# Order of the second value projection and the last mixing chunk in the tensor engine's software pipeline

A Trainium2 kernel in raw Bass, reviewed for correctness before it was run.

## The reference

~~~python
import numpy as np
import jax
import jax.numpy as jnp
def _softmax(x, axis=-1):
    return jax.nn.softmax(x, axis=axis)
def _gelu(x):
    return jax.nn.gelu(x, approximate=True)
def _silu(x):
    return jax.nn.silu(x)
def _sigmoid(x):
    return jax.nn.sigmoid(x)
def _layernorm(x, axis=-1, eps=1e-05):
    m = jnp.mean(x, axis=axis, keepdims=True)
    v = jnp.var(x, axis=axis, keepdims=True)
    return (x - m) / jnp.sqrt(v + eps)
def _scatter_add(tgt, idx, src, axis=0):
    return tgt.at[idx].add(src)
def _segment_sum(src, seg, n):
    return jax.ops.segment_sum(src, seg, n)
kernel_name = 'mk_conv_seq_d1_conv_nchw256_r2_398f8d'
def setup_inputs(seed: int=0):
    np.random.seed(seed)
    _w = jnp.asarray
    def _rec_inputs():
        import jax
        import jax.numpy as jnp
        _gk = jax.random.key(seed)
        x = -0.0002928 + 1 * jax.random.normal(jax.random.fold_in(_gk, 1), (4, 128, 32, 32), jnp.float32)
        return x
    x = _rec_inputs()
    def _L0_conv_setup():
        import jax, jax.numpy as jnp
        import numpy as np
        EPS = 1e-05
        N_GROUPS = 4
        key = jax.random.key(seed)
        ks = jax.random.split(key, 4)
        B, C, H, W = (4, 128, 32, 32)
        x = jax.random.normal(ks[0], (B, C, H, W), dtype=jnp.float32)
        gn_gamma = jnp.ones((C,), dtype=jnp.float32)
        gn_beta = jnp.zeros((C,), dtype=jnp.float32)
        w_qkv = jax.random.normal(ks[1], (3 * C, C), dtype=jnp.float32) / np.sqrt(C)
        b_qkv = jnp.zeros((3 * C,), dtype=jnp.float32)
        w_out = jax.random.normal(ks[2], (C, C), dtype=jnp.float32) / np.sqrt(C)
        b_out = jnp.zeros((C,), dtype=jnp.float32)
        return {'x': x, 'gn_gamma': gn_gamma, 'gn_beta': gn_beta, 'w_qkv': w_qkv, 'b_qkv': b_qkv, 'w_out': w_out, 'b_out': b_out}
    _L0_conv_all = _L0_conv_setup()
    _L0_conv_in = {k: v for k, v in _L0_conv_all.items() if k in ('gn_gamma', 'gn_beta', 'w_qkv', 'b_qkv', 'w_out', 'b_out')}
    del _L0_conv_all
    return {'x': x, 'L0_conv_gn_gamma': _L0_conv_in['gn_gamma'], 'L0_conv_gn_beta': _L0_conv_in['gn_beta'], 'L0_conv_w_qkv': _L0_conv_in['w_qkv'], 'L0_conv_b_qkv': _L0_conv_in['b_qkv'], 'L0_conv_w_out': _L0_conv_in['w_out'], 'L0_conv_b_out': _L0_conv_in['b_out']}
def reference(x, L0_conv_gn_gamma, L0_conv_gn_beta, L0_conv_w_qkv, L0_conv_b_qkv, L0_conv_w_out, L0_conv_b_out):
    import jax
    import jax.numpy as jnp
    def _L0_conv_ref(x, gn_gamma, gn_beta, w_qkv, b_qkv, w_out, b_out):
        import jax, jax.numpy as jnp
        import numpy as np
        EPS = 1e-05
        N_GROUPS = 4
        B, C, H, W = x.shape
        N = H * W
        xg = x.reshape(B, N_GROUPS, C // N_GROUPS, H, W)
        mu = xg.mean(axis=(2, 3, 4), keepdims=True)
        var = xg.var(axis=(2, 3, 4), keepdims=True)
        y = ((xg - mu) * jax.lax.rsqrt(var + EPS)).reshape(B, C, H, W)
        y = y * gn_gamma[None, :, None, None] + gn_beta[None, :, None, None]
        qkv = jnp.einsum('bchw,dc->bdhw', y, w_qkv) + b_qkv[None, :, None, None]
        q, k, v = jnp.split(qkv, 3, axis=1)
        q = q.reshape(B, C, N).transpose(0, 2, 1)
        k = k.reshape(B, C, N)
        v = v.reshape(B, C, N).transpose(0, 2, 1)
        scores = jnp.einsum('bnc,bcm->bnm', q, k) * C ** (-0.5)
        w = jax.nn.softmax(scores, axis=-1)
        a = jnp.einsum('bnm,bmc->bnc', w, v)
        a = a.transpose(0, 2, 1).reshape(B, C, H, W)
        out = jnp.einsum('bchw,dc->bdhw', a, w_out) + b_out[None, :, None, None]
        return x + out
    def _gn(v, G=32, eps=1e-05):
        B_, C_, H_, W_ = v.shape
        g = v.reshape(B_, G, C_ // G, H_, W_)
        m = jnp.mean(g, axis=(2, 3, 4), keepdims=True)
        s = jnp.var(g, axis=(2, 3, 4), keepdims=True)
        return ((g - m) / jnp.sqrt(s + eps)).reshape(v.shape)
    def _ln_c(v, eps=1e-06):
        m = jnp.mean(v, axis=1, keepdims=True)
        s = jnp.var(v, axis=1, keepdims=True)
        return (v - m) / jnp.sqrt(s + eps)
    def _ln_t(v, eps=1e-05):
        m = jnp.mean(v, axis=-1, keepdims=True)
        s = jnp.var(v, axis=-1, keepdims=True)
        return (v - m) / jnp.sqrt(s + eps)
    def _to_tokens(v):
        B_, C_, H_, W_ = v.shape
        return v.reshape(B_, C_, H_ * W_).transpose(0, 2, 1)
    def _from_tokens(t, like):
        B_, C_, H_, W_ = like.shape
        return t.transpose(0, 2, 1).reshape(B_, C_, H_, W_)
    x = _L0_conv_ref(x, L0_conv_gn_gamma, L0_conv_gn_beta, L0_conv_w_qkv, L0_conv_b_qkv, L0_conv_w_out, L0_conv_b_out)
    return x
_drawn_inputs = setup_inputs
def setup_inputs(seed=0):
    import zlib
    import numpy as np
    out = dict(_drawn_inputs(seed))
    spreads = {'L0_conv_gn_gamma': (1.0, 0.2),
     'L0_conv_gn_beta': (0.0, 0.1),
     'L0_conv_b_qkv': (0.0, 0.1),
     'L0_conv_b_out': (0.0, 0.1)}
    factors = {}
    for name, (base, spread) in spreads.items():
        noise = np.random.default_rng([zlib.crc32(name.encode()), seed]).standard_normal(out[name].shape)
        drawn = base * np.exp(spread * noise) if base else spread * noise
        out[name] = jnp.asarray(drawn.astype(out[name].dtype))
    for name, factor in factors.items():
        out[name] = (out[name] * factor).astype(out[name].dtype)
    return out
~~~

## The kernel before

This version passed the check below.

~~~python
import concourse.bass as bass
from concourse import mybir
from contextlib import ExitStack
def attention_kernel(nc, x, vectors, weights, out):
    fp32 = mybir.dt.float32
    fp32r = mybir.dt.float32r
    ALU = mybir.AluOpType
    ACT = mybir.ActivationFunctionType
    AX = mybir.AxisListType
    BATCHES, C, H, W = x.shape
    N = H * W
    GROUPS = 4
    CG = C // GROUPS
    EPS = 1e-5
    SCALE = float(C) ** -0.5
    HALF = 512
    HALVES = N // HALF
    BLOCKS = N // 128
    QB = HALF // 128
    KB = HALF // 128
    PAIR = BLOCKS // QB
    PJ = 6
    K0, Q0, K1, Q1, VA, VB = range(PJ)
    RING = 4
    x_v = x.rearrange("b c h w -> b c (h w)")
    out_v = out.rearrange("b c h w -> b c (h w)")
    ctx = ExitStack()
    with ctx:
        def sb(name, shape, dt=fp32):
            return ctx.enter_context(nc.sbuf_tensor(name, shape, dt))
        def ps(name, shape):
            return ctx.enter_context(nc.psum_tensor(name, shape, fp32))
        def sem(name):
            return ctx.enter_context(nc.semaphore(name))
        xs = sb("xs", [C, BATCHES * N])
        vecs = sb("vecs", [C, 6])
        GAMMA, BETA, BQ, BK, BV, BOUT = (vecs[:, i:i + 1] for i in range(6))
        ws = sb("ws", [128, 4, C])
        WQ_T, WK_T, WV, WOUT_T = (ws[:, i, :] for i in range(4))
        blank = sb("blank", [128, 128])
        ident = sb("ident", [128, 128])
        group_mean = sb("group_mean", [128, 128])
        minus_mean = sb("minus_mean", [128, 128])
        minus_half = sb("minus_half", [128, BATCHES])
        centring = sb("centring", [128, 128])
        wq_hi, wq_lo = sb("wq_hi", [C, C], fp32r), sb("wq_lo", [C, C], fp32r)
        wk_hi, wk_lo = sb("wk_hi", [C, C], fp32r), sb("wk_lo", [C, C], fp32r)
        wv_out = sb("wv_out", [C, C])
        bq_scaled = sb("bq_scaled", [C, 1])
        out_bias = sb("out_bias", [C, 1])
        stats = sb("stats", [C, BATCHES * HALVES, 6])
        mean_var = sb("mean_var", [C, BATCHES, 2])
        spread = sb("spread", [C, BATCHES])
        var_eps = sb("var_eps", [C, BATCHES])
        rstd = sb("rstd", [C, BATCHES])
        norm_a = sb("norm_a", [C, BATCHES])
        norm_b = sb("norm_b", [C, BATCHES])
        y = sb("y", [C, N])
        y_hi, y_lo = sb("y_hi", [C, N], fp32r), sb("y_lo", [C, N], fp32r)
        y_keys = sb("y_keys", [C, N])
        q_hi, q_lo = sb("q_hi", [C, N], fp32r), sb("q_lo", [C, N], fp32r)
        k_hi, k_lo = sb("k_hi", [C, 2 * N], fp32r), sb("k_lo", [C, 2 * N], fp32r)
        v_hi, v_lo = sb("v_hi", [128, N], fp32r), sb("v_lo", [128, N], fp32r)
        neg_max = sb("neg_max", [128, BLOCKS])
        row_sum = sb("row_sum", [128, BLOCKS])
        inv_sum = sb("inv_sum", [128, BLOCKS])
        probs = sb("probs", [128, RING, N])
        pt_hi = sb("pt_hi", [128, 2, BLOCKS, HALF], fp32r)
        pt_lo = sb("pt_lo", [128, 2, BLOCKS, HALF], fp32r)
        result = sb("result", [C, 2, HALF])
        scores = ps("scores", [128, 2, N])
        turned = ps("turned", [128, 2, HALF])
        mixed = ps("mixed", [C, HALF])
        projected = ps("projected", [128, HALF])
        FIRST_BANK = (projected, mixed, turned[:, 0, :], turned[:, 1, :])
        DEV, MINUS_MEAN, VARIANCE = 0, 8, 16
        s_x = [sem(f"x_loaded{b}") for b in range(BATCHES)]
        s_x0_right = sem("right_half_of_first_x_loaded")
        s_x1_right = sem("right_half_of_second_x_loaded")
        s_w = sem("weights_loaded")
        s_vecs = sem("vectors_loaded")
        s_blank = sem("blank_made")
        s_const = sem("constants_made")
        s_step = sem("dve_step")
        s_means = sem("channel_means_ready")
        s_gmean = sem("group_means_ready")
        s_spread = sem("channel_spreads_ready")
        s_gvar = sem("group_variances_ready")
        s_var_eps = sem("variance_eps_ready")
        s_rstd = sem("rstd_ready")
        s_norm = sem("norm_ready")
        s_w_hi = sem("weight_heads_ready")
        s_w_lo = sem("weight_tails_ready")
        s_wv = sem("folded_weights_ready")
        s_wv_out = sem("folded_weights_taken")
        s_y = sem("y_ready")
        s_y_0a = sem("first_y_left_half_ready")
        s_y_0b = sem("first_y_right_half_ready")
        s_y_hi_0 = sem("first_y_head_half_ready")
        s_y_lo_0a = sem("first_y_tail_left_half_ready")
        s_y_lo_0b = sem("first_y_tail_right_half_ready")
        s_y_hi = sem("y_head_ready")
        s_y_lo = sem("y_tail_ready")
        s_y_keys = sem("y_keys_ready")
        s_pj = sem("projected_ready")
        s_pj_hi = sem("projection_head_ready")
        s_pj_lo = sem("projection_tail_ready")
        s_scores = sem("scores_ready")
        s_max = sem("max_ready")
        s_exp = sem("exp_ready")
        s_inv = sem("inv_sum_ready")
        s_probs = sem("probs_normalised")
        s_turned = sem("probs_turned")
        s_pt_hi = sem("turned_head_ready")
        s_pt_lo = sem("turned_tail_ready")
        s_mixed = sem("mixed_chunk_done")
        s_result = sem("result_ready")
        s_stored = [sem("stored_even"), sem("stored_odd")]
        s_pool = sem("pool_go")
        block_ctx = ctx.enter_context(nc.Block())
        def wait(eng, s, value):
            if isinstance(value, int) and value <= 0:
                return
            eng.wait_ge(s, value)
        @block_ctx.sync
        def _(sp):
            sp.dma_start(xs[:, 0:HALF], x_v[0, :, 0:HALF]).then_inc(s_x[0], 16)
            sp.dma_start(ws[:, :, :], weights.rearrange("p (t c) -> p t c", t=4)).then_inc(s_w, 16)
            for h in range(HALVES):
                half = slice(h * HALF, (h + 1) * HALF)
                sp.dma_start(xs[:, N + h * HALF:N + (h + 1) * HALF],
                             x_v[1, :, half]).then_inc((s_x[1], s_x1_right)[h], 16)
            for b in range(2, BATCHES):
                sp.dma_start(xs[:, b * N:(b + 1) * N], x_v[b]).then_inc(s_x[b], 16)
            def store(b, g):
                sp.wait_ge(s_result, PAIR_GROUPS * b + g + 1)
                sp.dma_start(out_v[b, :, g * HALF:(g + 1) * HALF] if isinstance(b, int) else
                             out_v[bass.ds(b, 1), :, g * HALF:(g + 1) * HALF].rearrange("b c n -> (b c) n"),
                             result[:, g, :]).then_inc(s_stored[g], 16)
            with sp.Fori(0, BATCHES) as b:
                for g in range(PAIR_GROUPS):
                    store(b, g)
            for g in range(PAIR_GROUPS):
                sp.wait_ge(s_stored[g], 16 * BATCHES)
        @block_ctx.gpsimd
        def _(pool):
            pool.memset(ident[:, :], 0.0).then_inc(s_const, 1)
            pool.memset(group_mean[:, :], 0.0).then_inc(s_const, 1)
            pool.memset(minus_half[:, :], -0.5).then_inc(s_const, 1)
            pool.wait_ge(s_const, 3)
            pool.affine_select(out=ident[:, :], in_=ident[:, :], compare_op=ALU.not_equal, fill=1.0,
                               base=0, pattern=[[-1, 128]], channel_multiplier=1).then_inc(s_const, 1)
            for g in range(GROUPS):
                pool.wait_ge(s_const, 4 + g)
                pool.memset(group_mean[g * CG:(g + 1) * CG, g * CG:(g + 1) * CG], 1.0 / CG).then_inc(s_const, 1)
            pool.wait_ge(s_const, 4 + GROUPS)
            pool.tensor_tensor(centring[:, :], ident[:, :], group_mean[:, :], ALU.subtract).then_inc(s_const, 1)
            pool.tensor_scalar(minus_mean[:, :], group_mean[:, :], -1.0, None, ALU.mult).then_inc(s_const, 1)
            def rstd_of(lo, hi, n):
                pool.wait_ge(s_var_eps, n)
                pool.tensor_tensor(rstd[:, lo:hi], var_eps[:, lo:hi], minus_half[:, lo:hi],
                                   ALU.pow).then_inc(s_rstd, 1)
            def normalised_second():
                pool.wait_ge(s_norm, 2)
                pool.wait_ge(s_y_lo_0a, 1)
                pool.wait_ge(s_y_lo_0b, 1)
                pool.wait_ge(s_y_keys, 1)
                pool.tensor_scalar(y[:, :], xs[:, N:2 * N], norm_a[:, 1:2], norm_b[:, 1:2],
                                   ALU.mult, ALU.add).then_inc(s_y, 1)
            def y_tail(c, h):
                half = slice(h * HALF, (h + 1) * HALF)
                pool.wait_ge(s_y, c)
                pool.wait_ge(s_y_hi, c)
                pool.tensor_tensor(y_lo[:, half], y[:, half], y_hi[:, half].bitcast(fp32),
                                   ALU.subtract).then_inc(s_y_lo, 1)
            def normalise(b, i):
                pool.wait_ge(s_inv, BLOCKS * b + i + 1)
                pool.sem_inc(s_pool, 1)
                pool.tensor_scalar(probs[:, i % RING, :], probs[:, i % RING, :], inv_sum[:, i:i + 1], 1.0,
                                   ALU.mult, ALU.mult).then_inc(s_probs, 1)
            rstd_of(0, 1, 1)
            right = slice(HALF, N)
            pool.wait_ge(s_norm, 1)
            pool.tensor_scalar(y[:, right], xs[:, right], norm_a[:, 0:1], norm_b[:, 0:1],
                               ALU.mult, ALU.add).then_inc(s_y_0b, 1)
            pool.wait_ge(s_y_0b, 1)
            pool.wait_ge(s_y_hi_0, 2)
            pool.tensor_tensor(y_lo[:, right], y[:, right], y_hi[:, right].bitcast(fp32),
                               ALU.subtract).then_inc(s_y_lo_0b, 1)
            rstd_of(1, 2, 2)
            normalise(0, 0)
            normalise(0, 1)
            normalised_second()
            def steps(b, lo, hi, last=False, first=False):
                for i in range(lo, hi):
                    if i == 3 and not first:
                        y_tail(b + 1, 0)
                    if i + 2 < BLOCKS:
                        normalise(b, i + 2)
                    elif not last:
                        normalise(b + 1, i + 2 - BLOCKS)
                    if first and i == 1:
                        y_tail(1, 0)
                        y_tail(1, 1)
                    if first and i == 2:
                        rstd_of(2, BATCHES, 3)
                    if not first and i == 3:
                        y_tail(b + 1, 1)
            steps(0, 0, QB, first=True)
            with pool.Fori(0, BATCHES - 1) as b:
                steps(b, QB, BLOCKS)
                steps(b + 1, 0, QB)
            steps(BATCHES - 1, QB, BLOCKS, last=True)
        @block_ctx.scalar
        def _(act):
            act.dma_start(xs[:, HALF:N], x_v[0, :, HALF:N]).then_inc(s_x0_right, 16)
            act.dma_start(vecs[:, :], vectors).then_inc(s_vecs, 16)
            def y_head(c):
                act.wait_ge(s_y, c)
                act.wait_ge(s_pj, PJ * c - PJ + Q1 + 1)
                act.activation(y_hi[:, :], y[:, :], ACT.Copy).then_inc(s_y_hi, 1)
            def keep_y(c):
                if isinstance(c, int):
                    act.wait_ge(s_y_0a, 1)
                    act.wait_ge(s_y_0b, 1)
                else:
                    act.wait_ge(s_y, c)
                if not isinstance(c, int) or c >= 1:
                    act.wait_ge(s_pj, PJ * c)
                act.activation(y_keys[:, :], y[:, :], ACT.Copy).then_inc(s_y_keys, 1)
            def projection_head(c, p, bank=projected):
                act.wait_ge(s_pj, PJ * c + p + 1)
                bank = bank[:, 0:HALF]
                if p in (K0, K1):
                    half = bass.ds(c % 2 * N + (p - K0) // 2 * HALF, HALF)
                    act.activation(k_hi[:, half], bank, ACT.Identity, bias=BK).then_inc(s_pj_hi, 1)
                elif p in (Q0, Q1):
                    half = bass.ds((p - Q0) // 2 * HALF, HALF)
                    act.activation(q_hi[:, half], bank, ACT.Identity,
                                   bias=bq_scaled[:, :]).then_inc(s_pj_hi, 1)
                else:
                    half = bass.ds((p - VA) * HALF, HALF)
                    act.activation(v_hi[:, half], bank, ACT.Copy).then_inc(s_pj_hi, 1)
            def exponentials(b, i):
                act.wait_ge(s_max, BLOCKS * b + i + 1)
                wait(act, s_turned, 2 * (BLOCKS * b + i - RING + 1))
                act.activation(probs[:, i % RING, :], scores[:, i % 2, :], ACT.Exp,
                               bias=neg_max[:, i:i + 1], accum_out=row_sum[:, i:i + 1]).then_inc(s_exp, 1)
            def turned_heads(b, i):
                g = i // QB
                if i % QB == 0:
                    wait(act, s_mixed, QB * (PAIR_GROUPS * b + g - 1))
                for j in range(2):
                    act.wait_ge(s_turned, 2 * (BLOCKS * b + i) + j + 1)
                    act.activation(pt_hi[:, g, j * KB:(j + 1) * KB, i % QB * 128:(i % QB + 1) * 128],
                                   turned[:, j, :].rearrange("p (k n) -> p k n", k=KB),
                                   ACT.Copy).then_inc(s_pt_hi, 1)
            act.wait_ge(s_w, 16)
            act.activation(wq_hi[:, :], WQ_T, ACT.Copy, scale=SCALE).then_inc(s_w_hi, 1)
            act.activation(wk_hi[:, :], WK_T, ACT.Copy).then_inc(s_w_hi, 1)
            act.wait_ge(s_norm, 1)
            for h in range(HALVES):
                half = slice(h * HALF, (h + 1) * HALF)
                act.activation(y_hi[:, half], xs[:, half], ACT.Identity, scale=norm_a[:, 0:1],
                               bias=norm_b[:, 0:1]).then_inc(s_y_hi_0, 1)
            act.wait_ge(s_w_lo, 3)
            for p in (K0, Q0, K1, Q1):
                projection_head(0, p, FIRST_BANK[p])
            keep_y(0)
            exponentials(0, 0)
            exponentials(0, 1)
            def steps(b, lo, hi, last=False, first=False):
                for i in range(lo, hi):
                    if i == 4:
                        projection_head(b, VB)
                    if i in (5, 6) and not last:
                        projection_head(b + 1, {5: Q0, 6: K1}[i])
                    turned_heads(b, i)
                    if i == 2:
                        projection_head(b, VA)
                    if i in (4, 7) and not last:
                        projection_head(b + 1, {4: K0, 7: Q1}[i])
                    if i + 2 < BLOCKS:
                        exponentials(b, i + 2)
                    elif not last:
                        exponentials(b + 1, i + 2 - BLOCKS)
                    if i == (1 if first else 2):
                        y_head(b + 1)
                    if i == 4 and not last:
                        keep_y(b + 1)
            steps(0, 0, QB, first=True)
            with act.Fori(0, BATCHES - 1) as b:
                steps(b, QB, BLOCKS)
                steps(b + 1, 0, QB)
            steps(BATCHES - 1, QB, BLOCKS, last=True)
        @block_ctx.vector
        def _(dve):
            steps_done = [0]
            def step(ins):
                steps_done[0] += 1
                ins.then_inc(s_step, 1)
            def own_steps():
                dve.wait_ge(s_step, steps_done[0])
            def half_stats(b, h):
                if b > 1:
                    dve.wait_ge(s_x[b], 16)
                else:
                    dve.wait_ge((s_x[b], (s_x0_right, s_x1_right)[b])[h], 16)
                step(dve.bn_stats(stats[:, b * HALVES + h, :],
                                  xs[:, b * N + h * HALF:b * N + (h + 1) * HALF]))
            def channel_stats(lo, hi):
                own_steps()
                for b in range(lo, hi):
                    mm = dve.bn_aggr(mean_var[:, b, :], stats[:, b * HALVES:(b + 1) * HALVES, :]
                                     .rearrange("p a k -> p (a k)"))
                    mm.then_inc(s_means, 1)
            def channel_spreads(lo, hi, matmuls, sums):
                dve.wait_ge(s_gmean, matmuls)
                for b in range(lo, hi):
                    deviation = sums[:, DEV + b:DEV + b + 1]
                    mm = dve.scalar_tensor_tensor(out=spread[:, b:b + 1], in0=deviation, scalar=deviation,
                                                  in1=mean_var[:, b, 1:2], op0=ALU.mult, op1=ALU.add)
                    mm.then_inc(s_spread, 1)
            def variances(lo, hi, n, sums):
                dve.wait_ge(s_gvar, n)
                dve.tensor_scalar(var_eps[:, lo:hi], sums[:, VARIANCE + lo:VARIANCE + hi], EPS, None,
                                  ALU.add).then_inc(s_var_eps, 1)
            def coefficients(lo, hi, n, minus_means):
                dve.wait_ge(s_rstd, n)
                dve.wait_ge(s_gmean, 2 * n)
                step(dve.tensor_scalar(norm_a[:, lo:hi], rstd[:, lo:hi], GAMMA, None, ALU.mult))
                own_steps()
                for b in range(lo, hi):
                    mm = dve.scalar_tensor_tensor(out=norm_b[:, b:b + 1], in0=minus_means[:, MINUS_MEAN + b:MINUS_MEAN + b + 1], scalar=norm_a[:, b:b + 1],
                                                  in1=BETA, op0=ALU.mult, op1=ALU.add)
                    if b == hi - 1:
                        mm.then_inc(s_norm, 1)
                    else:
                        step(mm)
            def normalised(c, source):
                dve.wait_ge(s_y_lo, HALVES * (c - 1))
                dve.wait_ge(s_y_keys, c)
                dve.tensor_scalar(y[:, :], xs[:, bass.ds(source * N, N)], norm_a[:, bass.ds(source, 1)],
                                  norm_b[:, bass.ds(source, 1)], ALU.mult, ALU.add).then_inc(s_y, 1)
            def projection_tail(c, p, bank=projected):
                dve.wait_ge(s_pj_hi, PJ * c + p + 1)
                bank = bank[:, 0:HALF]
                if p in (K0, K1):
                    half = bass.ds(c % 2 * N + (p - K0) // 2 * HALF, HALF)
                    dve.scalar_tensor_tensor(out=k_lo[:, half], in0=bank, scalar=BK,
                                             in1=k_hi[:, half].bitcast(fp32), op0=ALU.add,
                                             op1=ALU.subtract).then_inc(s_pj_lo, 1)
                elif p in (Q0, Q1):
                    half = bass.ds((p - Q0) // 2 * HALF, HALF)
                    dve.scalar_tensor_tensor(out=q_lo[:, half], in0=bank, scalar=bq_scaled[:, :],
                                             in1=q_hi[:, half].bitcast(fp32), op0=ALU.add,
                                             op1=ALU.subtract).then_inc(s_pj_lo, 1)
                else:
                    half = bass.ds((p - VA) * HALF, HALF)
                    dve.tensor_tensor(v_lo[:, half], bank, v_hi[:, half].bitcast(fp32),
                                      ALU.subtract).then_inc(s_pj_lo, 1)
            def maximum(b, i):
                dve.wait_ge(s_scores, BLOCKS * b + i + 1)
                dve.tensor_reduce(neg_max[:, i:i + 1], scores[:, i % 2, :], AX.X, ALU.max,
                                  negate=True).then_inc(s_max, 1)
            def inverse_sum(b, i):
                dve.wait_ge(s_exp, BLOCKS * b + i + 1)
                dve.reciprocal(inv_sum[:, i:i + 1], row_sum[:, i:i + 1]).then_inc(s_inv, 1)
            def turned_tails(b, i):
                g = i // QB
                for j in range(2):
                    dve.wait_ge(s_pt_hi, 2 * (BLOCKS * b + i) + j + 1)
                    at = (slice(None), g, slice(j * KB, (j + 1) * KB), slice(i % QB * 128, (i % QB + 1) * 128))
                    dve.tensor_tensor(pt_lo[at], turned[:, j, :].rearrange("p (k n) -> p k n", k=KB),
                                      pt_hi[at].bitcast(fp32), ALU.subtract).then_inc(s_pt_lo, 1)
            def results(b, g, bank=mixed):
                group = PAIR_GROUPS * b + g
                dve.wait_ge(s_mixed, QB * (group + 1))
                if not isinstance(b, int) or b >= 1:
                    dve.wait_ge(s_stored[g], 16 * b)
                dve.scalar_tensor_tensor(out=result[:, g, :], in0=bank[:, :], scalar=out_bias[:, :],
                                         in1=xs[:, bass.ds(b * N + g * HALF, HALF)], op0=ALU.add,
                                         op1=ALU.add).then_inc(s_result, 1)
            dve.memset(blank[:, :], 0.0).then_inc(s_blank, 1)
            half_stats(0, 0)
            half_stats(0, 1)
            channel_stats(0, 1)
            channel_spreads(0, 1, 1, projected)
            dve.wait_ge(s_w_hi, 1)
            dve.scalar_tensor_tensor(out=wq_lo[:, :], in0=WQ_T, scalar=SCALE,
                                     in1=wq_hi[:, :].bitcast(fp32), op0=ALU.mult,
                                     op1=ALU.subtract).then_inc(s_w_lo, 1)
            half_stats(1, 0)
            variances(0, 1, 1, projected)
            dve.wait_ge(s_w_hi, 2)
            dve.tensor_tensor(wk_lo[:, :], WK_T, wk_hi[:, :].bitcast(fp32),
                              ALU.subtract).then_inc(s_w_lo, 1)
            half_stats(1, 1)
            dve.wait_ge(s_vecs, 16)
            coefficients(0, 1, 1, mixed)
            left = slice(0, HALF)
            dve.wait_ge(s_norm, 1)
            dve.tensor_scalar(y[:, left], xs[:, left], norm_a[:, 0:1], norm_b[:, 0:1],
                              ALU.mult, ALU.add).then_inc(s_y_0a, 1)
            dve.tensor_scalar(bq_scaled[:, :], BQ, SCALE, None, ALU.mult).then_inc(s_w_lo, 1)
            dve.wait_ge(s_y_0a, 1)
            dve.wait_ge(s_y_hi_0, 1)
            dve.tensor_tensor(y_lo[:, left], y[:, left], y_hi[:, left].bitcast(fp32),
                              ALU.subtract).then_inc(s_y_lo_0a, 1)
            dve.wait_ge(s_wv, 1)
            dve.tensor_copy(wv_out[:, :], scores[:, 1, 0:C]).then_inc(s_wv_out, 1)
            dve.tensor_tensor(out_bias[:, :], scores[:, 1, C:C + 1], BOUT, ALU.add).then_inc(s_wv_out, 1)
            channel_stats(1, 2)
            half_stats(2, 0)
            half_stats(2, 1)
            projection_tail(0, K0, FIRST_BANK[K0])
            projection_tail(0, Q0, FIRST_BANK[Q0])
            projection_tail(0, K1, FIRST_BANK[K1])
            channel_spreads(1, 2, 4, mixed)
            maximum(0, 0)
            maximum(0, 1)
            variances(1, 2, 2, mixed)
            inverse_sum(0, 0)
            projection_tail(0, Q1, FIRST_BANK[Q1])
            inverse_sum(0, 1)
            half_stats(3, 0)
            coefficients(1, 2, 2, mixed)
            def steps(b, lo, hi, last=False, first=False):
                for i in range(lo, hi):
                    ahead = (b, i + 2) if i + 2 < BLOCKS else (b + 1, i + 2 - BLOCKS)
                    if i == 6 and not last:
                        projection_tail(b + 1, K1)
                        turned_tails(b, i)
                    if i + 2 < BLOCKS or not last:
                        maximum(*ahead)
                    if i == 5 and not last:
                        projection_tail(b + 1, Q0)
                    if i != 6 or last:
                        turned_tails(b, i)
                    if i == 2:
                        projection_tail(b, VA)
                    if i == 4 and not last:
                        projection_tail(b + 1, K0)
                    if i == 7:
                        results(b, 0)
                    if i + 2 < BLOCKS or not last:
                        inverse_sum(*ahead)
                    if i == 7 and not last:
                        projection_tail(b + 1, Q1)
                    if first and i == 0:
                        half_stats(3, 1)
                        channel_stats(2, BATCHES)
                    if first and i == 1:
                        channel_spreads(2, BATCHES, 6, mixed)
                    if first and i == 2:
                        variances(2, BATCHES, 3, mixed)
                    if first and i == 3:
                        coefficients(2, BATCHES, 3, mixed)
                    if i == 2 and not first:
                        normalised(b + 1, (b + 1) % BATCHES)
                    if i == 3:
                        projection_tail(b, VB)
                    if i == 3 and not first:
                        results(b - 1, 1)
            steps(0, 0, QB, first=True)
            with dve.Fori(0, BATCHES - 1) as b:
                steps(b, QB, BLOCKS)
                steps(b + 1, 0, QB)
            steps(BATCHES - 1, QB, BLOCKS, last=True)
            results(BATCHES - 1, 1, projected)
        @block_ctx.tensor
        def _(pe):
            def minus_group_means(lo, hi, minus_means):
                pe.matmul(minus_means[:, MINUS_MEAN + lo:MINUS_MEAN + hi], minus_mean[:, :],
                          mean_var[:, lo:hi, 0], start=True, stop=True).then_inc(s_gmean, 1)
            def group_means(lo, hi, sums, minus_means=None):
                pe.wait_ge(s_means, hi)
                pe.matmul(sums[:, DEV + lo:DEV + hi], centring[:, :], mean_var[:, lo:hi, 0],
                          start=True, stop=True).then_inc(s_gmean, 1)
                if minus_means is not None:
                    minus_group_means(lo, hi, minus_means)
            def group_variances(lo, hi, sums):
                pe.wait_ge(s_spread, hi)
                pe.matmul(sums[:, VARIANCE + lo:VARIANCE + hi], group_mean[:, :], spread[:, lo:hi],
                          start=True, stop=True).then_inc(s_gvar, 1)
            def split_product(to, w_hi, w_lo, m_hi, m_lo):
                pe.matmul(to, w_hi, m_hi, start=True, stop=False)
                pe.matmul(to, w_hi, m_lo, start=False, stop=False)
                return pe.matmul(to, w_lo, m_hi, start=False, stop=True)
            def projection(c, p, bank=projected):
                if bank is projected:
                    wait(pe, s_pj_lo, PJ * c + p)
                if p in (K0, K1):
                    pe.wait_ge(s_y_lo, HALVES * (c - 1) + p // 2 + 1)
                if p in (K0, K1, Q0, Q1):
                    h = p // 2
                    w_hi, w_lo = (wk_hi, wk_lo) if p in (K0, K1) else (wq_hi, wq_lo)
                    half = slice(h * HALF, (h + 1) * HALF)
                    mm = split_product(bank[:, 0:HALF], w_hi[:, :], w_lo[:, :], y_hi[:, half], y_lo[:, half])
                else:
                    if p == VA:
                        pe.wait_ge(s_y_keys, c + 1)
                    for j in range(KB):
                        key = ((p - VA) * KB + j) * 128
                        mm = pe.matmul(projected[:, j * 128:(j + 1) * 128], y_keys[:, key:key + 128],
                                       wv_out[:, :], start=True, stop=True)
                mm.then_inc(s_pj, 1)
            def block_scores(b, i):
                if i == 0:
                    pe.wait_ge(s_pj_lo, PJ * b + K1 + 1)
                if i == QB:
                    pe.wait_ge(s_pj_lo, PJ * b + Q1 + 1)
                wait(pe, s_exp, BLOCKS * b + i - 1)
                query = slice(i * 128, (i + 1) * 128)
                keys = [bass.ds(b % 2 * N + h * HALF, HALF) for h in range(HALVES)]
                to = [scores[:, i % 2, h * HALF:(h + 1) * HALF] for h in range(HALVES)]
                for h in range(HALVES):
                    pe.matmul(to[h], q_hi[:, query], k_hi[:, keys[h]], start=True, stop=False)
                    pe.matmul(to[h], q_hi[:, query], k_lo[:, keys[h]], start=False, stop=False)
                for h in range(HALVES):
                    mm = pe.matmul(to[h], q_lo[:, query], k_hi[:, keys[h]], start=False, stop=True)
                mm.then_inc(s_scores, 1)
            def turn(b, i):
                pe.wait_ge(s_probs, BLOCKS * b + i + 1)
                for j in range(2):
                    wait(pe, s_pt_lo, 2 * (BLOCKS * b + i - 1) + j + 1)
                    for k in range(KB):
                        key = (j * KB + k) * 128
                        mm = pe.transpose(turned[:, j, k * 128:(k + 1) * 128],
                                          probs[:, i % RING, key:key + 128], ident[:, :])
                    mm.then_inc(s_turned, 1)
            def mix(b, g, chunk, bank=mixed):
                group = PAIR_GROUPS * b + g
                if chunk == 0 and bank is mixed:
                    wait(pe, s_result, group)
                    if not isinstance(b, int):
                        pe.wait_ge(s_norm, 3)
                if chunk % 2 == 0:
                    pe.wait_ge(s_pt_lo, 2 * (QB * group + QB - 1) + chunk // 2 + 1)
                    if g == 0:
                        pe.wait_ge(s_pj_lo, PJ * b + (VA, VB)[chunk // 2] + 1)
                for k in range(PAIR * chunk, PAIR * (chunk + 1)):
                    channels = slice(k * 128, (k + 1) * 128)
                    pe.matmul(bank[:, :], v_hi[:, channels], pt_hi[:, g, k, :], start=(k == 0), stop=False)
                    pe.matmul(bank[:, :], v_hi[:, channels], pt_lo[:, g, k, :], start=False, stop=False)
                    mm = pe.matmul(bank[:, :], v_lo[:, channels], pt_hi[:, g, k, :], start=False,
                                   stop=(k == BLOCKS - 1))
                mm.then_inc(s_mixed, 1)
            def keep_warm(count):
                for _ in range(count):
                    pe.matmul(scores[:, 0, 0:128], blank[:, :], blank[:, :], start=True, stop=True)
            pe.wait_ge(s_blank, 1)
            keep_warm(WARM[0])
            pe.wait_ge(s_const, 6 + GROUPS)
            group_means(0, 1, projected)
            keep_warm(WARM[1])
            group_variances(0, 1, projected)
            minus_group_means(0, 1, mixed)
            pe.wait_ge(s_w, 16)
            pe.wait_ge(s_vecs, 16)
            pe.matmul(scores[:, 1, 0:C], WV, WOUT_T, start=True, stop=True)
            pe.matmul(scores[:, 1, C:C + 1], WOUT_T, BV, start=True, stop=True).then_inc(s_wv, 1)
            keep_warm(WARM[2])
            pe.wait_ge(s_norm, 1)
            pe.wait_ge(s_w_lo, 2)
            halves = [slice(h * HALF, (h + 1) * HALF) for h in range(HALVES)]
            to = [bank[:, 0:HALF] for bank in FIRST_BANK]
            def head_products(p, w_hi, w_lo):
                pe.matmul(to[p], w_hi[:, :], y_hi[:, halves[p // 2]], start=True, stop=False)
                pe.matmul(to[p], w_lo[:, :], y_hi[:, halves[p // 2]], start=False, stop=False)
            def tail_product(p, w_hi):
                pe.matmul(to[p], w_hi[:, :], y_lo[:, halves[p // 2]], start=False, stop=True).then_inc(s_pj, 1)
            pe.wait_ge(s_y_hi_0, 1)
            head_products(K0, wk_hi, wk_lo)
            head_products(Q0, wq_hi, wq_lo)
            pe.wait_ge(s_y_lo_0a, 1)
            tail_product(K0, wk_hi)
            tail_product(Q0, wq_hi)
            pe.wait_ge(s_y_hi_0, 2)
            head_products(K1, wk_hi, wk_lo)
            pe.wait_ge(s_y_lo_0b, 1)
            tail_product(K1, wk_hi)
            head_products(Q1, wq_hi, wq_lo)
            tail_product(Q1, wq_hi)
            to = [scores[:, 0, half] for half in halves]
            query = slice(0, 128)
            pe.wait_ge(s_pj_hi, Q0 + 1)
            pe.matmul(to[0], q_hi[:, query], k_hi[:, halves[0]], start=True, stop=False)
            pe.wait_ge(s_pj_lo, K0 + 1)
            pe.matmul(to[0], q_hi[:, query], k_lo[:, halves[0]], start=False, stop=False)
            pe.wait_ge(s_pj_hi, K1 + 1)
            pe.matmul(to[1], q_hi[:, query], k_hi[:, halves[1]], start=True, stop=False)
            pe.wait_ge(s_pj_lo, Q0 + 1)
            pe.matmul(to[0], q_lo[:, query], k_hi[:, halves[0]], start=False, stop=True)
            pe.matmul(to[1], q_lo[:, query], k_hi[:, halves[1]], start=False, stop=False)
            group_means(1, 2, mixed, mixed)
            pe.wait_ge(s_pj_lo, K1 + 1)
            pe.matmul(to[1], q_hi[:, query], k_lo[:, halves[1]], start=False, stop=True).then_inc(s_scores, 1)
            pe.wait_ge(s_wv_out, 2)
            block_scores(0, 1)
            group_variances(1, 2, mixed)
            def steps(b, lo, hi, last=False, first=False):
                for i in range(lo, hi):
                    scored = (b, i + 2) if i + 2 < BLOCKS else (b + 1, i + 2 - BLOCKS)
                    ahead = i + 2 < BLOCKS or not last
                    if i == 6 and not last:
                        projection(b + 1, K1)
                    elif ahead:
                        block_scores(*scored)
                    if i == 5 and not last:
                        projection(b + 1, Q0)
                    if first and i == 0:
                        pe.wait_ge(s_pj_lo, Q1 + 1)
                    turn(b, i)
                    if first and i == 1:
                        pe.wait_ge(s_norm, 2)
                        group_means(2, BATCHES, mixed, mixed)
                    if first and i == 2:
                        group_variances(2, BATCHES, mixed)
                    if i == 2:
                        projection(b, VA)
                    if i in (4, 7) and not last:
                        projection(b + 1, {4: K0, 7: Q1}[i])
                    if i >= QB:
                        mix(b, 0, i - QB)
                    elif not first:
                        mix(b - 1, 1, i)
                    if i == 6 and ahead:
                        block_scores(*scored)
                    if i == 3:
                        projection(b, VB)
            steps(0, 0, QB, first=True)
            with pe.Fori(0, BATCHES - 1) as b:
                steps(b, QB, BLOCKS)
                steps(b + 1, 0, QB)
            steps(BATCHES - 1, QB, BLOCKS, last=True)
            for chunk in range(QB):
                mix(BATCHES - 1, 1, chunk, projected)
WARM = (10, 2, 6)
PAIR_GROUPS = 2
_N = 'L0_conv_'
def kernel(**inputs):
    import numpy as _np
    import concourse.bacc as _bacc
    from concourse import mybir as _mybir
    from concourse.bass_utils import run_bass_kernel_spmd as _run
    x = _np.ascontiguousarray(inputs['x'])
    c = x.shape[1]
    wq, wk, wv = _np.asarray(inputs[_N + 'w_qkv']).reshape(3, c, c)
    bq, bk, bv = _np.asarray(inputs[_N + 'b_qkv']).reshape(3, c)
    vectors = _np.ascontiguousarray(_np.stack(
        [inputs[_N + 'gn_gamma'], inputs[_N + 'gn_beta'], bq, bk, bv, inputs[_N + 'b_out']], axis=1))
    weights = _np.ascontiguousarray(_np.concatenate(
        [wq.T, wk.T, wv, _np.asarray(inputs[_N + 'w_out']).T], axis=1))
    nc = _bacc.Bacc("TRN2", target_bir_lowering=False, num_devices=1)
    arrays, args = {}, []
    for name, a in (("x", x), ("vectors", vectors), ("weights", weights)):
        arrays[f"in_{name}_dram"] = a
        args.append(nc.dram_tensor(f"in_{name}_dram", a.shape, _mybir.dt.from_np(a.dtype), kind="ExternalInput").ap())
    args.append(nc.dram_tensor("out_0_dram", x.shape, _mybir.dt.float32, kind="ExternalOutput").ap())
    attention_kernel(nc, *args)
    r = _run(nc, [arrays], core_ids=[0])
    return r.results[0]["out_0_dram"]
~~~

## The change

The kernel runs group norm, split-precision projections, attention and a folded output projection for four images, with the engines pipelined across query blocks by hand-written semaphores. This version issues both halves of the value projection from one place in the tensor engine's `steps`: VA at block 2 and VB at block 3, each directly after the block's transposes and ahead of the previous image's mixing chunk. VB then finishes earlier, so ScalarE and VectorE can take its head and tail sooner while the tensor engine goes on with `mix(b - 1, 1, 3)`.

~~~diff
--- before.py
+++ after.py
@@ -616,20 +616,18 @@
                         pe.wait_ge(s_norm, 2)
                         group_means(2, BATCHES, mixed, mixed)
                     if first and i == 2:
                         group_variances(2, BATCHES, mixed)
-                    if i == 2:
-                        projection(b, VA)
+                    if i in (2, 3):
+                        projection(b, {2: VA, 3: VB}[i])
                     if i in (4, 7) and not last:
                         projection(b + 1, {4: K0, 7: Q1}[i])
                     if i >= QB:
                         mix(b, 0, i - QB)
                     elif not first:
                         mix(b - 1, 1, i)
                     if i == 6 and ahead:
                         block_scores(*scored)
-                    if i == 3:
-                        projection(b, VB)
             steps(0, 0, QB, first=True)
             with pe.Fori(0, BATCHES - 1) as b:
                 steps(b, QB, BLOCKS)
                 steps(b + 1, 0, QB)
~~~

## The check

The check is the build for the chip, then a run in the instruction-level simulator with its race detector on. The run must end, and the outputs must be finite and agree with the reference within bounds. The ways it can end:

A. it passes
B. a data race: two accesses to the same memory (SBUF, PSUM or DRAM) that nothing orders, a PSUM bank conflict among them
C. a semaphore race: a wait that different increments can meet, or an increment or clear that is not ordered with a wait and can change what the wait sees
D. deadlock or hang: instructions wait on each other for ever, whether the build finds the cycle, the simulator stops, or the run times out
E. NaN or inf turns up in an output or on the way
F. wrong values: finite, but they differ from the reference by more than the check allows
G. a read of memory that was never written or still holds another tile's data, or an access out of bounds
H. the build refuses the kernel: no space, an operand or instruction that the hardware rules do not allow, or a check of the builder such as low-precision accumulation
I. the chip stops the program with an error

## The review, before the run

Only the PE order at `i == 3` changes. Before, it was `turn(b, 3)`, `mix(b - 1, 1, 3)`, `projection(b, VB)`. Now it is `turn(b, 3)`, `projection(b, VB)`, `mix(b - 1, 1, 3)`. At `i == 2` VA already preceded the mix, so that order is unchanged.

**v_hi and v_lo (least trust).** Both are single buffers of `[128, N]`, with no copy per image. `projection_head(b, VB)` on ACT writes `v_hi[:, 512:1024]`, and `projection_tail(b, VB)` on DVE writes `v_lo[:, 512:1024]`. The readers on PE are the mixes, where chunk c reads k = 2c and 2c+1. Chunks 0 and 1 read columns 0..511, chunk 2 reads 512..767 and chunk 3 reads 768..1023.

For VA the order works. It overwrites 0..511 and is issued after chunks 0 and 1 of `mix(b - 1, 1, ...)`, so its `s_pj` increment implies that those reads are over.

VB overwrites 512..1023, so it must follow chunk 3. The old order gave that for nothing. The Trainium skill's page "TensorE: Matmul & The Clock Gate" says matmuls complete in program order, so the `s_pj` increment on VB also covered chunk 3.

Now take b = 1.
- PE waits `s_pj_lo >= 11`, runs VB and raises `s_pj` to 12. It then starts the six matmuls of `mix(0, 1, 3)`, which read `v_hi` and `v_lo` at 768..1023 for image 0.
- ACT's head waits only `act.wait_ge(s_pj, PJ * c + p + 1)`, which is 12, and writes `v_hi[:, 512:1024]` for image 1.
- DVE's tail waits only `s_pj_hi >= 12` and writes `v_lo[:, 512:1024]`.

Other waits that might order them:
- ACT waits `s_mixed >= 4 * (2 + 1 - 1) = 8` in `turned_heads(1, 4)`, but `projection_head(b, VB)` comes before that call at `i == 4`.
- DVE waits `s_mixed >= 8` in `results(0, 1)`, but that comes after `projection_tail(b, VB)`.
- ACT's preceding `exponentials(1, 5)` depends on `s_max`, hence on scores issued before `turn(1, 3)`. That says nothing about the later mix.

So columns 768..1023 of `v_hi` and `v_lo` are written with nothing ordering the write after the PE reads. This recurs for b = 1, 2 and 3 through `steps(b + 1, 0, QB)`. With b = 0 the `first` flag skips the mix, so image 0's VB is clean. If the overwrite lands early, image b-1's second query half would mix image b's values for the last two key blocks.

**Bank `projected`.** VB waits `s_pj_lo >= 6b + 5`, so VA's tail has left the bank. `mix(b - 1, 1, 3)` uses `mixed`, a different bank. Safe.

**y_keys.** `keep_y(b + 1)` waits `s_pj >= 6(b + 1)`, which is VB complete. Safe.

**pt_hi/pt_lo.** Group 1 is rewritten only after `turned_heads(b, 4)` sees `s_mixed >= 8b`. Chunk 3 still provides that count. Safe.

**mixed and result.** `results(b - 1, 1)` waits `s_mixed >= 8b`, and the next group's chunk 0 waits `s_result`. Unchanged.

**Deadlock.** VB needs only VA's tail, which DVE issues at `i == 2` after ACT's head. The mix at chunk 3 has no wait. ACT and DVE reach their `s_mixed` waits after VB's head and tail, and PE issues VB before the mix. There is no cycle.

**Semaphore counts.** Each trip still gives six `s_pj` increments and eight `s_mixed`. Each of these is raised by one engine in program order, so no wait can be met by the wrong increment.

**Build, shapes, initialisation.** No operand, dtype, slice or allocation changes, and no new read precedes its first write. Any stale mix would be finite, so NaN is unlikely.

Wrong values are the other visible effect, but the detector should report the unordered accesses first.

A 4%, B 89%, C 1%, D 1%, E 0.5%, F 3.5%, G 0.5%, H 0.3%, I 0.2%.

Forecast: B.

## The result

The version failed with a data race.

~~~text
RaceCondition: Single-core race (core 0)
WRITE(v_hi) without proper synchronization with prior op READ(v_hi) which is PE instruction #293, but this WRITE is only synchronized with PE instructions through #291.
Prior Instruction I-1460 :  PE Matmult out=[dt.float32@mixed_set:[[512, 128], [1, 512]]] in=[dt.float32r@pt_lo_set+7168:[[8192, 128], [1, 512]], dt.float32r@v_hi_set+768:[[1024, 128], [1, 128]]] start_tensor_calc=False stop_tensor_calc=False tile_size=(128, 128) tile_position=(0, 0) 
Current Instruction I-279 : ACT Activation wait:S[projected_ready]>=R[Activation_tmp_276] out=[dt.float32r@v_hi_set+512:[[1024, 128], [1, 512]]] in=[dt.float32@projected_set:[[512, 128], [1, 512]], 0, 1, 0] func=ActivationFunctionType.Copy  update:S[projection_head_ready]++1
~~~

## The repair

A later version passed the same check. Against the failing version:

~~~diff
--- before.py
+++ after.py
@@ -271,13 +271,11 @@
             exponentials(0, 1)
             def steps(b, lo, hi, last=False, first=False):
                 for i in range(lo, hi):
-                    if i == 4:
-                        projection_head(b, VB)
                     if i in (5, 6) and not last:
                         projection_head(b + 1, {5: Q0, 6: K1}[i])
                     turned_heads(b, i)
-                    if i == 2:
-                        projection_head(b, VA)
+                    if i in (2, 3):
+                        projection_head(b, {2: VA, 3: VB}[i])
                     if i in (4, 7) and not last:
                         projection_head(b + 1, {4: K0, 7: Q1}[i])
                     if i + 2 < BLOCKS:
@@ -617,8 +615,8 @@
                         group_means(2, BATCHES, mixed, mixed)
                     if first and i == 2:
                         group_variances(2, BATCHES, mixed)
-                    if i in (2, 3):
-                        projection(b, {2: VA, 3: VB}[i])
+                    if i == 2:
+                        projection(b, VA)
                     if i in (4, 7) and not last:
                         projection(b + 1, {4: K0, 7: Q1}[i])
                     if i >= QB:
@@ -627,6 +625,8 @@
                         mix(b - 1, 1, i)
                     if i == 6 and ahead:
                         block_scores(*scored)
+                    if i == 3:
+                        projection(b, VB)
             steps(0, 0, QB, first=True)
             with pe.Fori(0, BATCHES - 1) as b:
                 steps(b, QB, BLOCKS)
~~~

## Which parts matter

Each of these was run through the same check:

- only the part of the repair at lines 274 to 275 (from `if i == 4:`) of the failing version: deadlocked ("DeadlockException: Deadlock detected! / simulate(): machine quiescent with 6 timeline(s) still parked — deadlock: /   core 0 I-155: parked on SemWait { wait: SyncWait { sync_type: semaphore, id: 137, ant_name: Some("inv_sum_ready"), wait_mode: sem_ge_reg, wait_value: None, wait_reg: Some("Pool_tmp_152") }, receive_overhead_ns: 8 }")
- only the part of the repair at lines 279 to 280 (from `if i == 2:`) of the failing version: failed with a data race ("RaceCondition: Single-core race (core 0) / WRITE(v_hi) without proper synchronization with prior op WRITE(v_hi) which is Activation instruction #27, but this WRITE is only synchronized with Activation instructions through #24. / Prior Instruction I-267 : ACT Activation wait:S[projected_ready]>=6 out=[dt.float32r@v_hi_set+512:[[1024, 128], [1, 512]]] in=[dt.float32@projected_set:[[512, 128], [1, 512]], 0, 1, 0] func=ActivationFunctionType.Copy  update:S[projection_head_ready]++1")
- only the part of the repair at lines 620 to 621 (from `if i in (2, 3):`) of the failing version: deadlocked ("DeadlockException: Deadlock detected! / simulate(): machine quiescent with 7 timeline(s) still parked — deadlock: /   core 0 I-155: parked on SemWait { wait: SyncWait { sync_type: semaphore, id: 137, ant_name: Some("inv_sum_ready"), wait_mode: sem_ge_reg, wait_value: None, wait_reg: Some("Pool_tmp_152") }, receive_overhead_ns: 8 }")
- only the part of the repair at lines 630 to 630 (from `steps(0, 0, QB, first=True)`) of the failing version: failed with a data race ("PsumBankConflict: PSUM bank conflict (core 0): Activation READ(projected) and the earlier PE WRITE(projected) both use PSUM bank 7, partitions 0-31, and nothing orders them: the earlier instruction is PE instruction #121 and engine Activation is only synchronized with PE instructions through #117. Two engines may not access one 2048-byte PSUM bank within the same 32-partition quadrant at the same time, reads included and whether or not their bytes overlap (here partitions 0-127 on PE and 0-127 on Activation): the bank is one single-ported RAM per partiti")
- the repair without its part at lines 274 to 275 (from `if i == 4:`) of the failing version: failed with a data race ("RaceCondition: Single-core race (core 0) / WRITE(v_hi) without proper synchronization with prior op WRITE(v_hi) which is Activation instruction #27, but this WRITE is only synchronized with Activation instructions through #24. / Prior Instruction I-267 : ACT Activation wait:S[projected_ready]>=6 out=[dt.float32r@v_hi_set+512:[[1024, 128], [1, 512]]] in=[dt.float32@projected_set:[[512, 128], [1, 512]], 0, 1, 0] func=ActivationFunctionType.Copy  update:S[projection_head_ready]++1")
- the repair without its part at lines 279 to 280 (from `if i == 2:`) of the failing version: deadlocked ("DeadlockException: Deadlock detected! / simulate(): machine quiescent with 6 timeline(s) still parked — deadlock: /   core 0 I-155: parked on SemWait { wait: SyncWait { sync_type: semaphore, id: 137, ant_name: Some("inv_sum_ready"), wait_mode: sem_ge_reg, wait_value: None, wait_reg: Some("Pool_tmp_152") }, receive_overhead_ns: 8 }")

## Why

**The fault.** `v_hi` is one `[128, N]` buffer shared by all images. The change moved `projection(b, VB)` on PE ahead of `mix(b - 1, 1, i)` at `i == 3`. That mix chunk has i = 3, so it covers k = 6 and 7 and reads `v_hi` columns 768..1023 of the previous image. ACT's `projection_head(b, VB)` overwrites columns 512..1023 after one wait, `act.wait_ge(s_pj, PJ * c + p + 1)`. With VB issued first, that wait no longer covers the chunk.

**The numbers in the message.** Count PE matmuls and transposes from 1.
- The prologue ends at #50.
- The `first` steps add 67: four score blocks and four turns of 6 + 8, three small group matmuls, and VA and VB of 4 each. Image 0's VB ends at #117. The run of line 630 alone agrees: it names #117, and #121 after a second VB.
- `steps(0, QB, BLOCKS)` in PE's first trip adds 92: four score blocks, turns and mixes (80) and four projections of 3. That gives #209.
- `steps(1, 0, QB)` adds 20 at `i == 0` and at `i == 1`, and 24 at `i == 2`, giving #273. At `i == 3` scores reach #279, the turn #287 and VB #291.

So #291 is image 1's last VB matmul, which raises `s_pj` to 12. #292 to #297 are `mix(0, 1, 3)`. #293 is the second of these, with `pt_lo` offset 7168 = 4096 + 6·512 (g = 1, k = 6) and `v_hi` offset 768 = 6·128. The writer is the head of image 1, which stands at `i == 4` in ACT's loop trip b = 1. It is ordered only through #291, as the tool says.

**What cures it.** The PE part (lines 620–621 and the re-added `if i == 3: projection(b, VB)`) puts VB after the chunk. The same `s_pj` wait then implies that the chunk is over, because matmuls complete in program order. This is a cure, since the write is really ordered after the reads.

**What is unrelated.** The ACT part moves the VB head from `i == 4` to `i == 3`. It is not needed: undoing the PE change alone gives the earlier kernel, which passed. The repaired kernel passed the check with the move and the cured PE order together. The ACT move alone, on the failing PE order, was not run; its wait is the same, so the same race would be expected.

**The runs of parts** mostly show halves of moves.
- Line 630 alone issues VB twice, and the second write to `projected` meets ACT's read.
- Lines 279–280 alone, and the repair without 274–275, both leave two VB heads on ACT. The second writes `v_hi` unordered with the first.
- Lines 274–275 alone, and the repair without 279–280, leave no VB head. In code order, DVE's VB tail at `i == 3` stands before its `inverse_sum(0, 6)` at `i == 4`, and ACT's next head is image 1's K0. The tail waits for `s_pj_hi` 6, K0's head waits for `s_pj` 7, PE's K0 waits for `s_pj_lo` 6, and that count is the tail's. Pool then parks on `inv_sum_ready`.
- Lines 620–621 alone remove VB from PE. `s_pj` stays at 5. ACT's VB head waits for 6, DVE's tail waits for that head, and PE's K0 waits for the tail.

**Not settled.** The evidence does not say why #293 is named and not #292, which reads the same columns. `v_lo` has the same exposure through DVE's tail, but the run stopped at `v_hi`. Whether the values would have come out wrong is not shown.

## On a chip

It could do harm: ACT may overwrite `v_hi` columns 768..1023 while PE still mixes the previous image, giving finite wrong outputs for that image's second query half. The Trainium skill's "Trainium Architecture — The Big Picture" calls unsynchronised concurrent access to one memory a real hazard, and the code holds no other wait between the two. How often the timing would bring it about on a chip is not shown.

## The review in hindsight

The review was right, in both the letter and the place. The deciding step was to treat `v_hi` and `v_lo` as single buffers with no copy per image and map each mix chunk to columns: "chunk 2 reads 512..767 and chunk 3 reads 768..1023". It then saw that VB's `s_pj` increment had been covering chunk 3 only through its place in PE's order.

It went on to rule out other waits that might have ordered them, including `s_mixed >= 8` in `turned_heads(1, 4)`, which stands after the VB head in ACT's code. Its b = 1 case is the one the tool reported, with image 1's head against image 0's chunk. The `v_lo` half of its claim is sound by the code but was not reached by the run. No real flaw appears.

## What to carry to other kernels

When instructions on one engine are reordered, list which buffers the later ones read and which semaphore increments the earlier ones carry. On the tensor engine, where matmuls complete in program order, a matmul's increment also vouches for the matmuls issued before it, so moving it ahead of them silently withdraws that cover. DMAs issued from one engine do not in general complete in order, so a DMA's increment does not in general give such cover. For a buffer kept without a copy per trip, check that the next writer's wait counts the completion of the last read, or of something that cannot complete before it. When an operation with semaphore counts is moved, removal and insertion must go together: the half moves run here deadlocked or raced.
